# A change to a kernel

A Trainium2 kernel in raw Bass. Each change is traced through the code before it is run; then its result is given, and at the end why.

## The inputs

From the reference program:

~~~python
kernel_name = 'mk_seq_preln_d2_jaxref_r8_1499e8'
~~~

The reference program's inputs, by name, type and shape:

~~~text
L0_attn_hidden_states: float32 [4, 1024, 128]
L0_attn_wq: float32 [128, 128]
L0_attn_bq: float32 [128]
L0_attn_wk: float32 [128, 128]
L0_attn_bk: float32 [128]
L0_attn_wv: float32 [128, 128]
L0_attn_bv: float32 [128]
L0_attn_wo: float32 [128, 128]
L0_attn_bo: float32 [128]
L0_attn_wfq: float32 [128, 128]
L0_attn_bfq: float32 [128]
L0_attn_wfg: float32 [128, 128]
L0_attn_bfg: float32 [128]
L0_attn_up: float32 [16, 1, 8]
L0_attn_uz: float32 [16, 1, 8]
L0_ffn_gate_w: float32 [64, 128]
L0_ffn_gate_b: float32 [64]
L0_ffn_w1: float32 [64, 88, 128]
L0_ffn_w2: float32 [64, 128, 88]
L0_ffn_w3: float32 [64, 88, 128]
L0_ffn_ws1: float32 [176, 128]
L0_ffn_ws2: float32 [128, 176]
L0_ffn_ws3: float32 [176, 128]
L1_attn_ln1_g: float32 [128]
L1_attn_ln1_b: float32 [128]
L1_attn_wq: float32 [128, 128]
L1_attn_wk: float32 [128, 128]
L1_attn_wv: float32 [128, 128]
L1_attn_wo: float32 [128, 128]
L1_attn_bo: float32 [128]
L1_attn_ln2_g: float32 [128]
L1_attn_ln2_b: float32 [128]
L1_attn_w_ff1: float32 [128, 512]
L1_attn_b_ff1: float32 [512]
L1_attn_w_ff2: float32 [512, 128]
L1_attn_b_ff2: float32 [128]
L1_attn_w_d: float32 [128, 128]
L1_attn_b_d: float32 [128]
L1_ffn_router_w: float32 [8, 128]
L1_ffn_gate_w: float32 [8, 128, 256]
L1_ffn_gate_b: float32 [8, 256]
L1_ffn_up_w: float32 [8, 128, 256]
L1_ffn_up_b: float32 [8, 256]
L1_ffn_down_w: float32 [8, 256, 128]
L1_ffn_down_b: float32 [8, 128]
~~~

## The kernel

This version passes the check below. Parts that the changes do not touch are left out, as marked.

~~~python
from contextlib import ExitStack
import concourse.bass as bass
from concourse import mybir
F32 = mybir.dt.float32
F32R = mybir.dt.float32r
BF16 = mybir.dt.bfloat16
I32 = mybir.dt.int32
U32 = mybir.dt.uint32
ALU = mybir.AluOpType
ACT = mybir.ActivationFunctionType
X_AXIS = mybir.AxisListType.X
P = 128
D = 128
B, S = 4, 1024
NT = B * S // P
TB = S // P
H0, DH0 = 16, 8
GH = 4
NG = H0 // GH
R = 32
EPS = 1e-5
START = 1
def stand_alone(eng):
    eng.nop(nofuse=True)
class Steps:
    def __init__(self, eng, sem, base=0, alone=False):
        self.eng, self.sem, self.base, self.alone, self.n = eng, sem, base, alone, 0
    def done(self, ins):
        ins.then_inc(self.sem, 1)
        self.n += 1
    def settle(self):
        self.eng.wait_ge(self.sem, self.base + self.n)
        if self.alone:
            stand_alone(self.eng)
    def do(self, ins):
        self.done(ins)
        self.settle()
def project_batches(nc, t, sem, ps):
    ctx = ExitStack()
    with ctx:
        def sb(name, shape, dt=F32):
            return ctx.enter_context(nc.sbuf_tensor(name, shape, dt))
# ... lines 43 to 62 left out
        X, qkv, gco = t["X"], t["qkv"], t["gco"]
        first_rows, more_rows = sem("p1_first_rows"), sem("p1_more_rows")
        loaded, st_own, own, rst, trd, turned, xts, act, pe = (sem("p1_" + n) for n in (
            "loaded", "stat_steps", "dve_steps", "rstd_ready", "xn_ready", "xn_turned", "xn_copied",
# ... lines 67 to 71 left out
        def _(sp):
            def rows(b, counter):
                sp.dma_start(X[:, b * TB:(b + 1) * TB, :],
                             t["x"][b].rearrange("(t p) d -> p t d", p=P)).then_inc(counter, 16)
            rows(0, first_rows)
            for i, n in enumerate(("wq", "wk", "wv")):
# ... lines 78 to 82 left out
            for i, n in enumerate(("bq", "bk", "bv")):
                sp.dma_start(biases[:, i * D:(i + 1) * D],
                             t[n].partition_broadcast(P)).then_inc(loaded, 16)
            for i, n in enumerate(("bq", "bfq", "bfg", "up", "uz")):
                v = t[n] if n[0] == "b" else t[n].rearrange("h a d -> (h a d)")
                sp.dma_start(cols[:, i:i + 1], v.rearrange("(p a) -> p a", a=1)).then_inc(loaded, 16)
            for b in range(1, B):
# ... lines 90 to 94 left out
        def batches(eng, body):
            body(0, True, False)
            with eng.Fori(1, B - 1) as b:
                body(b, False, False)
            body(B - 1, False, True)
        @block.gpsimd
        def _(pool):
            pool.memset(half[:], -0.5).then_inc(halfs, 1)
            pool.wait_ge(halfs, 1)
            with pool.Fori(0, B) as b:
# ... lines 105 to 114 left out
            pool.wait_ge(halfs, 1 + len(t["cleared"]) + NG + GH)
            pool.wait_ge(evac, TB)
            pool.wait_ge(own, 3 + DVE_STEPS)
            build_rows(pool, t, slice(0, TB), 0, Steps(pool, t["rows_steps"]))
        @block.vector
        def _(dve):
            def statistics(b):
                s = Steps(dve, st_own, b * STAT_STEPS, alone=True)
                for i in range(TB):
                    s.done(dve.bn_stats(stats[:, i, :], X[:, b * TB + i, :]))
                s.settle()
# ... lines 126 to 128 left out
                s.do(dve.tensor_scalar(rstd[:], mv[:, :, 1], EPS, None, ALU.add))
                assert s.n == STAT_STEPS
            def normalise(b):
                dve.wait_ge(rst, b + 1)
                for i in range(TB):
                    last = dve.tensor_scalar(xn[:, i, :], X[:, b * TB + i, :], mv[:, i, 0:1],
                                             rstd[:, i:i + 1], ALU.subtract, ALU.mult)
                last.then_inc(trd, 1)
            def body(b, first, last):
                s = Steps(dve, own, 3 + b * DVE_STEPS, alone=True)
                dve.wait_ge(act, b * ACT_STEPS + 2)
                s.do(dve.reduce_sum(glo[:, 0:1], qT[:], X_AXIS))
# ... lines 141 to 144 left out
                s.do(dve.tensor_tensor(cbias[:, 1:2], ps[6][:, 0:1], cbias[:, 0:1], ALU.add))
                for i in range(TB):
                    dve.wait_ge(tok, b * TB + i + 1)
                    dve.tensor_tensor(qkv[:, b * TB + i, :], ps[4 + i % 2][:, 0:3 * D], biases[:],
                                      ALU.add).then_inc(evac, 1)
# ... lines 150 to 152 left out
                s.do(dve.tensor_scalar(g1[:], ez[:], 1.0, None, ALU.add))
                s.do(dve.reciprocal(g2[:], g1[:, :, 0, :]))
                s.do(dve.tensor_scalar(g2[:], g2[:], float(S), -float(S // 2), ALU.mult, ALU.add))
# ... lines 156 to 160 left out
                assert s.n == DVE_STEPS, s.n
# ... lines 162 to 164 left out
            s0 = Steps(dve, own)
            for i in range(2):
                s0.done(dve.tensor_scalar(upz[:, i, :], hmask[:], cols[:, 3 + i:4 + i], None, ALU.mult))
            s0.do(dve.tensor_tensor(cbias[:, 0:1], cols[:, 1:2], cols[:, 2:3], ALU.add))
            normalise(0)
            dve.wait_ge(more_rows, 16 * (B - 1))
            batches(dve, body)
        @block.scalar
        def _(a):
            a.wait_ge(loaded, N_LOADED)
            def turned_rows(b):
                a.wait_ge(turned, b + 1)
                a.activation(xT[:], t["tp"][:], ACT.Copy).then_inc(xts, 1)
            def body(b, first, last):
                s = Steps(a, act, b * ACT_STEPS)
# ... lines 180 to 192 left out
                assert s.n == ACT_STEPS
# ... lines 194 to 196 left out
            batches(a, body)
        @block.tensor
        def _(e):
# ... lines 200 to 234 left out
            batches(e, body)
POOL_STEPS = 14
def build_rows(pool, t, tiles, g, s):
# ... lines 238 to 240 left out
    part = lambda w: qkv[:, tiles, w * D + g * R:w * D + (g + 1) * R].rearrange("p t (h d) -> p t h d", h=GH)
# ... lines 242 to 245 left out
    s.done(pool.tensor_copy(k[:, :, :, 0:8], part(1)))
    s.done(pool.tensor_copy(q[:, :, :, 24], co(0)))
    s.done(pool.tensor_copy(q[:, :, :, 28], co(1)))
    s.done(pool.tensor_copy(v[:, :, :, 0:DH0], part(2)))
    s.settle()
    s.done(pool.tensor_copy(q[:, :, :, 0:8], tmp))
    s.done(pool.tensor_copy(k[:, :, :, 16:24], f32(k[:, :, :, 0:8])))
    s.done(pool.tensor_tensor(k[:, :, :, 8:16], part(1), f32(k[:, :, :, 0:8]), ALU.subtract))
    s.done(pool.tensor_copy(q[:, :, :, 25], f32(q[:, :, :, 24])))
    s.done(pool.tensor_tensor(q[:, :, :, 26], co(0), f32(q[:, :, :, 24]), ALU.subtract))
    s.settle()
    s.done(pool.tensor_copy(q[:, :, :, 27], f32(q[:, :, :, 26])))
    s.done(pool.tensor_tensor(q[:, :, :, 29], co(1), f32(q[:, :, :, 28]), ALU.subtract))
    s.done(pool.tensor_copy(q[:, :, :, 8:16], f32(q[:, :, :, 0:8])))
    s.done(pool.tensor_tensor(q[:, :, :, 16:24], tmp, f32(q[:, :, :, 0:8]), ALU.subtract))
    assert s.n == POOL_STEPS, s.n
def attention_buffers(t, sb, sem):
    f32 = lambda ap: ap.bitcast(F32)
    t["qrow"] = sb("qrow", [P, TB, GH, R], F32R)
    t["krow"] = sb("krow", [P, TB, GH, R], F32R)
    t["kconst_sb"] = sb("kconst", [P, TB, 8])
    t["scaled"] = sb("scaled", [P, TB, R])
    t["vaug"] = [sb(f"vaug{i}", [P, TB, GH, R]) for i in range(NG)]
    t["zeros"] = sb("zeros", [P, 512])
    t["qscale"] = sb("qscale", [P, TB])
    t["cleared"] = [(f32(t["qrow"][:]), 0.0), (t["qscale"][:], DH0 ** -0.5), (t["zeros"][:], 0.0),
                    *((v[:], 0.0) for v in t["vaug"])]
class Ring:
    BANKS = 3
# ... lines 275 to 295 stand in the diff
        n -= self.BANKS
        while n >= 0 and self.events[n][1] == "-":
            n -= self.BANKS
        return n
def attend(nc, t, sem, ps):
    ctx = ExitStack()
    with ctx:
        def sb(name, shape, dt=F32):
            return ctx.enter_context(nc.sbuf_tensor(name, shape, dt))
        STEPS = 16
        BS = NG * STEPS
# ... lines 307 to 317 stand in the diff
        ctxT = [sb(f"ctxT{i}", [P, QH]) for i in range(2)]
        rden = sb("rden", [P, 2, 4, GH])
        att = t["att"]
        qrow, krow, vaug, zeros = (t[n] for n in ("qrow", "krow", "vaug", "zeros"))
        pool_own = t["rows_steps"]
# ... lines 323 to 331 stand in the diff
            out = []
# ... lines 333 to 339 stand in the diff
            return [(at + 3.2 + 1.5 * i, "QQKK"[i], v, i % 2) for i in range(4)]
        def maxima_turned(v):
            return [(STEPS * v - LEAD + 1.2, "M", v, None)]
        def context_turned(u):
            return [(8 * u + 10.4, "C", u, None)]
        LAST_ROWS = maxima(0, range(STEPS))[-1][3]
        ALL, EARLY, LATE = range(STEPS), range(LEAD), range(LEAD, STEPS)
        FIRST = [(-40 + 0.1 * i, "QQKK"[i], 0, i % 2) for i in range(4)] + maxima(0, ALL)\
            + operands_of(1) + maxima_turned(0) + maxima(1, EARLY)
        def batch_events(first, last):
            out = [] if first else context_turned(-1)
            out += maxima(1, LATE) + maxima_turned(1)
            for g in range(2, NG + 2):
                if g < NG or not last:
                    out += operands_of(g)
            for g in range(2, NG):
                out += maxima(g, ALL) + maxima_turned(g)
            if not last:
                out += maxima(NG, ALL) + maxima_turned(NG) + maxima(NG + 1, EARLY)
            for u in range(2 * NG - 1):
                out += context_turned(u)
            if last:
                out += [(BS + 1, "C", 2 * NG - 1, None)]
            elif not first:
# ... lines 364 to 367 left out
        def ring_of(b, first, last):
            if first:
                return batch0
            if last:
                r = Ring(batch_events(False, False), batch0, b)
                r.events = sorted(batch_events(False, True), key=lambda x: x[0])
                return r
            return Ring(batch_events(False, False), batch0, b)
        for r in (first_ring, batch0, ring_of(1, False, False)):
            assert all(x[1] == "X" for x in r.events[-Ring.BANKS:])
        def batches(eng, body):
            body(0, True, False)
            with eng.Fori(1, B - 1) as b:
                body(b, False, False)
            body(B - 1, False, True)
        @block.sync
        def _(sp):
            rows = t["ybuf"].rearrange("(p n) d -> p (n d)", p=P)
            W = zeros.shape[1]
            PER = ZERO_FILLS // (B * NG)
            assert rows.shape[1] == W * ZERO_FILLS
            with sp.Fori(0, B) as b:
                for u in range(NG):
                    sp.wait_ge(m_copied, b * NG + u + 1)
                    for h in range(GH):
                        sp.dma_start(
                            f32(qT[u][h * R + 30:h * R + 32, :]).rearrange("l (i q) -> l i q", i=TB),
                            f32(mT[u % 2][h * 2 * TB:(h + 1) * 2 * TB, :])).then_inc(m_in, 16)
                    for z in range(PER):
                        sp.dma_start(rows[:, bass.ds(((b * NG + u) * PER + z) * W, W)], zeros[:])\
                            .then_inc(zeroed, 16)
            sp.wait_ge(zeroed, 16 * ZERO_FILLS)
        @block.gpsimd
        def _(pool):
            def build(b, u):
                v = b * NG + u
                s = Steps(pool, pool_own, v * POOL_STEPS, alone=True)
                s.settle()
# ... lines 406 to 417 stand in the diff
                _, kind, u, at = ring.events[n]
                if kind == "-":
                    return
                bank = tp[ring.bank(n)]
                m = ring.before(n)
                if m < 0:
                    if ring.after is not None:
                        e.wait_ge(tp_free, ring.by_dve + (m + 1))
                else:
                    _, was, w, half = ring.events[m]
                    if was in "QK":
# ... lines 429 to 434 stand in the diff
                    e.wait_ge(half_copied, b * 2 * NG + u + 1)
# ... lines 436 to 442 stand in the diff
                    r = slice(h * R, (h + 1) * R)
                    last = e.matmul(bank[:], qT[u % NG][r, i * P:(i + 1) * P],
                                    kT[u % NG][r, c * 512:(c + 1) * 512], start=True, stop=True)
                elif kind == "M":
                    e.wait_ge(dve_own, (b * NG + u + 1) * M_STEPS)
                    stand_alone(e)
                    last = e.transpose(bank[0:GH * 2 * TB, 0:P],
                                       f32(mrow[:]).rearrange("p h l i -> p (h l i)"), t["ident"][:])
                else:
                    e.wait_ge(pool_own, (b * NG + u + 1) * POOL_STEPS)
                    src = {"Q": qrow, "K": krow}[kind]
                    for i in range(4):
                        last = e.transpose(bank[:, i * P:(i + 1) * P],
                                           f32(src[:, 4 * at + i, :, :]).rearrange("p h r -> p (h r)"),
# ... lines 457 to 468 left out
            def values_half(b, k, part, first):
                if first and k < 0:
                    return
                g, hf, kt = k // STEPS % NG, k // 8 % 2, k % 8
                e.wait_ge(p_ready, b * 2 * BS + 2 * k + 2)
                if kt == 0 and part == 0 and (k or not first):
                    e.wait_ge(half_copied, b * 2 * NG + k // 8)
                q = slice(part * QH // 2, (part + 1) * QH // 2)
                for h in range(GH):
                    last = e.matmul(ctxp[h * R:(h + 1) * R, q], vaug[g][:, kt, h, :],
                                    probs[:, (2 * k + h // 2) % SLOTS, h % 2, q],
                                    start=(kt == 0 and part == 0), stop=(kt == 7), skip_group_check=True)
                if part:
                    last.then_inc(pv_done, 1)
            def body(b, first, last):
                ring = ring_of(b, first, last)
                seen = [0]
                def events_to(place):
                    while seen[0] < len(ring.events) and ring.events[seen[0]][0] < place:
                        event(b, ring, seen[0])
                        seen[0] += 1
                for k in range(BS):
                    if k % STEPS == 0:
                        e.wait_ge(m_in, (b * NG + k // STEPS + 1) * 16 * GH)
# ... lines 493 to 498 left out
                    events_to(k + 1)
                    if (k - 1) % 8:
                        values_half(b, k - 1, 0, first)
                if last:
                    values_half(b, BS - 2, 1, first)
                    for part in range(2):
                        values_half(b, BS - 1, part, first)
                    events_to(BS + 2)
            for n in range(len(first_ring.events)):
                event(0, first_ring, n)
            batches(e, body)
        @block.scalar
        def _(a):
            def operands(b, ring, n):
# ... lines 513 to 519 stand in the diff
                else:
                    dst = {"Q": qT, "K": kT}[kind][u % NG]
                    a.activation(dst[:, c * 512:(c + 1) * 512], bank[:], ACT.Copy).then_inc(qk_copied, 1)
            def context(b, u):
                a.wait_ge(pv_done, b * BS + 8 * (u + 1))
# ... lines 525 to 531 stand in the diff
                    if n % 2 == 0 and (k >= 4 or not first):
                        a.wait_ge(pv_done, b * BS + k - 3)
                    a.activation(probs[:, n % SLOTS, :, :], scores[:, n % 2, :, :], ACT.Exp)\
                        .then_inc(p_ready, 1)
                    while turns and ring.events[turns[0]][0] < k + (1 if n % 2 else 0.5):
                        operands(b, ring, turns.pop(0))
                    if n % 2 == 0 and k % 8 == 1 and (k > 1 or not first):
                        context(b, k // 8 - 1)
# ... lines 540 to 546 stand in the diff
        def _(dve):
            def row_maxima(b, u, ring, n):
                dve.wait_ge(tp_free, ring.emptied(n))
# ... lines 550 to 555 stand in the diff
                assert s.n == M_STEPS
            def event(b, ring, n):
                _, kind, u, at = ring.events[n]
                bank = tp[ring.bank(n)]
                if kind == "C":
                    dve.wait_ge(tp_full, ring.full(n))
                    v = bank[:].rearrange("p (i h r) -> p i h r", i=4, h=GH)
                    dve.reciprocal(rden[:, u % 2], v[:, :, :, DH0]).then_inc(dve_c, 1)
                    dve.wait_ge(dve_c, b * 2 * NG + u + 1)
                    g, hf = u // 2 % NG, u % 2
                    tiles = bass.ds(b * TB + (4 * hf if u >= 0 else -4), 4)
                    o = att[:, tiles, g * R:(g + 1) * R].rearrange("p i (h d) -> p i h d", h=GH)
                    dve.tensor_tensor(o, v[:, :, :, 0:DH0],
                                      rden[:, u % 2].unsqueeze(3).broadcast_to([P, 4, GH, DH0]),
                                      ALU.mult).then_inc(tp_free, 1)
                elif kind == "X":
                    dve.wait_ge(tp_full, ring.full(n))
                    h, i, c = at
                    dve.reduce_max(mx[:, h, i, c:c + 1], bank[:], X_AXIS).then_inc(tp_free, 1)
                    if at == LAST_ROWS:
                        row_maxima(b, u, ring, n)
            def body(b, first, last):
                ring = ring_of(b, first, last)
                for n in range(len(ring.events)):
                    event(b, ring, n)
            for n in range(len(first_ring.events)):
                event(0, first_ring, n)
            batches(dve, body)
# ... lines 584 to 588 left out
N_TOK = B * S
def chunks(eng, body):
    body(0, 0, True, False)
    with eng.Fori(0, NC // 2 - 1) as c2:
# ... lines 593 to 595 left out
def normalise_chunk(dve, out, src, mv, c):
    for k in range(CH):
        tile = c * CH + k
        last = dve.tensor_scalar(out[:, k, :], src[:, tile, :], mv[:, 0, bass.ds(tile, 1)],
                                 mv[:, 1, bass.ds(tile, 1)], ALU.subtract, ALU.mult)
    return last
def finish_stats(dve, s, stats, mv, tmp, n):
    s.done(dve.tensor_tensor(mv[:, 0, :], stats[:, :, 1], stats[:, :, 4], ALU.add))
    s.done(dve.tensor_tensor(tmp[:, 0, :], stats[:, :, 1], stats[:, :, 4], ALU.subtract))
    s.do(dve.tensor_tensor(tmp[:, 1, :], stats[:, :, 2], stats[:, :, 5], ALU.add))
    s.done(dve.tensor_scalar(mv[:, 0, :], mv[:, 0, :], 0.5, None, ALU.mult))
    s.done(dve.tensor_scalar(tmp[:, 1, :], tmp[:, 1, :], 1.0 / D, EPS, ALU.mult, ALU.add))
    s.do(dve.scalar_tensor_tensor(out=tmp[:, 0, :], in0=tmp[:, 0, :], scalar=0.25, in1=tmp[:, 0, :],
                                  op0=ALU.mult, op1=ALU.mult))
    s.do(dve.tensor_tensor(mv[:, 1, :], tmp[:, 0, :], tmp[:, 1, :], ALU.add))
STATS_STEPS = 7
def output_projection(nc, t, sem, ps):
    ctx = ExitStack()
    with ctx:
        def sb(name, shape, dt=F32):
            return ctx.enter_context(nc.sbuf_tensor(name, shape, dt))
# ... lines 617 to 620 left out
        X, att, mv = t["X"], t["att"], t["mv"]
        loaded, biased, taken, turned, turned_sb, proj, added, own, varr = (sem("p3_" + n) for n in (
            "loaded", "x_biased", "ctx_taken", "turned", "turned_copied", "projected", "added",
            "dve_steps", "var_ready"))
# ... lines 625 to 633 left out
        def _(pool):
            pool.wait_ge(loaded, 32)
            with pool.Fori(0, NC) as c:
                pool.tensor_tensor(X[:, bass.ds(c * CH, CH), :], X[:, bass.ds(c * CH, CH), :],
                                   bo[:].unsqueeze(1).broadcast_to([P, CH, D]), ALU.add).then_inc(biased, 1)
# ... lines 639 to 642 left out
        def _(a):
            def take(c, i):
                a.activation(ctile[:, i, :, :], att[:, bass.ds(c * CH, CH), :], ACT.Copy).then_inc(taken, 1)
            def body(c, i, first, last):
                if not last:
                    a.wait_ge(turned, START + c)
                    take(c + 1, 1 - i)
                a.wait_ge(turned, START + c + 1)
                a.activation(cT[:, i, :], ps[i][:], ACT.Copy).then_inc(turned_sb, 1)
# ... lines 652 to 661 left out
            def body(c, i, first, last_chunk):
                if not last_chunk:
                    turn(c + 1, 1 - i)
                e.wait_ge(turned_sb, c + 1)
                if not first:
                    e.wait_ge(added, START + c - 1)
                for k in range(CH):
                    last = e.matmul(ps[2 + i][:, k * D:(k + 1) * D], cT[:, i, k * P:(k + 1) * P], wo[:],
                                    start=True, stop=True)
                last.then_inc(proj, 1)
# ... lines 672 to 674 left out
        def _(dve):
            def statistics(c):
                for k in range(CH):
                    dve.bn_stats(stats[:, c * CH + k, :], X[:, c * CH + k, :]).then_inc(t["stat_sem"], 1)
            def body(c, i, first, last):
                dve.wait_ge(proj, c + 1)
                dve.wait_ge(biased, c + 1)
                xc = X[:, bass.ds(c * CH, CH), :]
                dve.tensor_tensor(xc, xc, ps[2 + i][:].rearrange("p (k d) -> p k d", k=CH),
                                  ALU.add).then_inc(added, 1)
                if not first:
                    dve.wait_ge(added, START + c)
                    statistics(c - 1)
# ... lines 688 to 691 left out
            finish_stats(dve, Steps(dve, own), stats, mv, tmp, NT)
def load_weights(sp, w):
    for dst, src in w["transfers"]:
        sp.dma_start(dst, src).then_inc(w["loaded"], 16)
# ... lines 696 to 703 left out
def gate_and_shared(nc, t, sem, ps):
    ctx = ExitStack()
    with ctx:
        def sb(name, shape, dt=F32):
            return ctx.enter_context(nc.sbuf_tensor(name, shape, dt))
# ... lines 709 to 713 left out
        mx, den = sb("gmx", [P, 2, CH]), sb("gden", [P, 2, CH])
# ... lines 715 to 721 left out
        X, mv, keys = t["X"], t["mv"], t["keys"]
        (pool_own, norm, turned, turned_sb, up, sil, hrd, down, gat, ex, own, kt, stored, ysum) = (
            sem("p4_" + n) for n in ("pool_steps", "x_normed", "turned", "turned_copied", "up_done", "silu_done",
                                     "hidden_ready", "down_done", "gate_done", "exp_done", "dve_steps",
# ... lines 726 to 731 left out
        def _(sp):
            for counter in (stored, hrd, ysum, kt, t["keys_in"]):
                sp.sem_inc(counter, START)
            with sp.Fori(0, NC // 2) as c2:
# ... lines 736 to 741 left out
        def _(pool):
# ... lines 743 to 745 left out
            def body(c, i, first, last):
                s = Steps(pool, pool_own, c * POOL_CHUNK, alone=True)
                score = xrow[:, i, :, D:D + E0]
                pool.wait_ge(own, FIRST + c * DVE_STEPS + 4)
                stand_alone(pool)
                s.do(pool.tensor_tensor(score, score, bc(den[:, i, :]), ALU.mult))
                s.do(pool.tensor_tensor(sel[:], score, gb[:].unsqueeze(1).broadcast_to([P, CH, E0]),
                                        ALU.add))
                pool.wait_ge(own, FIRST + c * DVE_STEPS + 6 + 2 * CH)
                stand_alone(pool)
                if not first:
                    pool.wait_ge(kt, START + c)
                    stand_alone(pool)
                s.do(pool.tensor_tensor(keyrow[:], mask[:], bc(tokv[:, bass.ds(c * CH, CH)]), ALU.mult))
                assert s.n == POOL_CHUNK
# ... lines 761 to 766 left out
            def body(c, i, first, last):
                a.wait_ge(up, c + 1)
                a.wait_ge(hrd, START + c)
                a.activation(silu[:], t["bank23"][0:I0, :], ACT.Silu).then_inc(sil, 1)
                if not last:
                    exponentials(c + 1, 1 - i)
# ... lines 773 to 775 left out
        def _(e):
# ... lines 777 to 782 left out
            def gate(c, i, first=False):
                e.wait_ge(turned_sb, c + 1)
                if not first:
                    e.wait_ge(own, FIRST + (c - 1) * DVE_STEPS + 2)
                    stand_alone(e)
# ... lines 788 to 791 left out
            def turn_keys(c):
                e.wait_ge(pool_own, (c + 1) * POOL_CHUNK)
                e.wait_ge(t["keys_in"], START + c)
                stand_alone(e)
# ... lines 796 to 807 left out
            def body(c, i, first, last_chunk):
                e.wait_ge(turned_sb, c + 1)
                e.wait_ge(hrd, START + c)
                for w, bank in ((ws1, 2), (ws3, 4)):
                    for f in range(2):
                        last = e.matmul(ps[bank + f][0:I0, :], w[:, f * I0:(f + 1) * I0], xnT[:, i, :],
                                        start=True, stop=True)
                last.then_inc(up, 1)
                if not last_chunk:
                    turn(c + 1, 1 - i)
                if not first:
                    turn_keys(c - 1)
                    down_rows(c - 1, 1 - i)
                if not last_chunk:
                    gate(c + 1, 1 - i)
                else:
                    turn_keys(c)
                    down_rows(c, i)
# ... lines 826 to 829 left out
        def _(dve):
            Steps(dve, own).do(dve.memset(zero[:], 0.0))
            def bc(ap):
                return ap.unsqueeze(2).broadcast_to([P, CH, E0])
            def normalise(c, i):
                normalise_chunk(dve, xrow[:, i, :, 0:D], X, mv, c).then_inc(norm, 1)
# ... lines 836 to 838 left out
            def logits(c, i):
                s = Steps(dve, own, FIRST + c * DVE_STEPS, alone=True)
                dve.wait_ge(gat, c + 1)
                g = ps[1][:, 0:CH * E0].rearrange("p (k e) -> p k e", k=CH)
                s.do(dve.reduce_max(mx[:, i, :], g, X_AXIS))
                s.do(dve.tensor_tensor(sc[:], g, bc(mx[:, i, :]), ALU.subtract))
            def sums(c, i):
                s = Steps(dve, own, FIRST + c * DVE_STEPS + 2, alone=True)
                dve.wait_ge(ex, c + 1)
                s.do(dve.reduce_sum(den[:, i, :], xrow[:, i, :, D:D + E0], X_AXIS))
                s.done(dve.reciprocal(den[:, i, :], den[:, i, :]))
            def picks(c, i):
                s = Steps(dve, own, FIRST + c * DVE_STEPS + 4, alone=True)
                dve.wait_ge(pool_own, c * POOL_CHUNK + 2)
                stand_alone(dve)
                for k in range(CH):
                    s.done(dve.max(top[:, k, :], sel[:, k, :]))
                s.settle()
# ... lines 857 to 859 left out
            def masks(c, first):
                s = Steps(dve, own, FIRST + c * DVE_STEPS + 5 + 2 * CH, alone=True)
                s.settle()
                if not first:
                    dve.wait_ge(pool_own, c * POOL_CHUNK)
                    stand_alone(dve)
                s.done(dve.tensor_tensor(mask[:], rep[:], sel[:], ALU.not_equal))
            def ranks(c, i):
                s = Steps(dve, own, FIRST + c * DVE_STEPS + 6 + 2 * CH, alone=True)
                s.settle()
                for k in range(CH):
                    s.done(dve.tensor_tensor_scan(xrow[:, i, k, D + E0:ROW], mask[:, k, :], zero[:],
                                                  0.0, ALU.add, ALU.add))
                assert 6 + 2 * CH + s.n == DVE_STEPS
# ... lines 874 to 876 left out
            def finish(c):
# ... lines 878 to 881 left out
                xc = X[:, bass.ds(c * CH, CH), :]
                dve.tensor_tensor(xc, xc, ps[6][:].rearrange("p (k d) -> p k d", k=CH),
                                  ALU.add).then_inc(ysum, 1)
# ... lines 885 to 908 left out
def pick_slots(nc, t, sem, ps):
    ctx = ExitStack()
    with ctx:
        def sb(name, shape, dt=F32):
            return ctx.enter_context(nc.sbuf_tensor(name, shape, dt))
# ... lines 914 to 916 left out
        first = sb("firstk", [P, CAP])
# ... lines 918 to 924 left out
        def _(dve):
            s = Steps(dve, own)
# ... lines 927 to 941 left out
            s.do(dve.tensor_scalar(t["tok"][:], slotv[:], -1.0, float(N_TOK), ALU.mult, ALU.add))
# ... lines 943 to 949 left out
def routed_experts(nc, t, sem, ps):
    ctx = ExitStack()
    with ctx:
        def sb(name, shape, dt=F32):
            return ctx.enter_context(nc.sbuf_tensor(name, shape, dt))
# ... lines 955 to 970 left out
        (ixr, dxr, gth, turned, turned_sb, up, sil, hrd, down, own, sct, freed, yrd) = (
            sem("p6_" + n) for n in (
                "index_ready", "target_ready", "gathered", "turned", "turned_copied", "up_done",
                "silu_done", "hidden_ready", "down_done", "dve_steps", "scattered", "scatter_over",
# ... lines 975 to 978 left out
        def groups(eng, body):
            for g in range(2):
                body(g, g, g, False, 0)
            with eng.Fori(1, NGR // 2 - 1) as g2:
# ... lines 983 to 990 left out
            def body(g, i, before, last, pair):
                if before >= 2:
                    sp.wait_ge(up, START + g - 1)
                sp.dma_start(w1[:, i, :], t["w1T"][:, bass.ds(g * EG * I0, EG * I0)]).then_inc(w13[i], 16)
                sp.dma_start(w3[:, i, :], t["w3T"][:, bass.ds(g * EG * I0, EG * I0)]).then_inc(w13[i], 16)
                if before >= 2:
                    sp.wait_ge(down, START + g - 1)
                sp.dma_start(w2[:, i, :], t["w2T"][:, bass.ds(g * EG * D, EG * D)]).then_inc(wd[i], 16)
            groups(sp, body)
        @block.gpsimd
        def _(pool):
            def gather(g, i, before):
# ... lines 1003 to 1007 left out
                stand_alone(pool)
# ... lines 1009 to 1031 left out
            def body(g, i, before, last, pair):
                if not last:
                    gather(g + 1, 1 - i, before + 1)
                if before:
                    scatter(g - 1, 1 - i, before - 1)
                if last:
                    scatter(g, i, before)
# ... lines 1039 to 1062 left out
            def body(g, i, before, last_group, pair):
                e.wait_ge(turned_sb, g + 1)
                e.wait_ge(w13[i], (pair + 1) * 32)
                e.wait_ge(hrd, START + g)
                for w, bank in ((w1, 1), (w3, 2)):
                    for x in range(EG):
                        last = e.matmul(ps[bank][0:I0, x * CAP:(x + 1) * CAP],
                                        w[:, i, x * I0:(x + 1) * I0], xT[:, x * CAP:(x + 1) * CAP],
                                        start=True, stop=True)
                last.then_inc(up, 1)
                if before:
                    down_rows(g - 1, 1 - i, pair if i else pair - 1)
                if last_group:
                    down_rows(g, i, pair)
                else:
                    turn(g + 1, 1 - i)
# ... lines 1079 to 1112 left out
            def body(g, i, before, last, pair):
                dve.wait_ge(sil, g + 1)
                dve.tensor_tensor(hid[:, i, :], silu[:], ps[2][0:I0, :], ALU.mult).then_inc(hrd, 1)
                if before:
                    results(g - 1, 1 - i)
                if last:
                    results(g, i)
                else:
                    addresses(g + 1, 1 - i, before + 1)
                    turned_rows(g + 1)
# ... lines 1123 to 1155 left out
def combine(nc, t, sem, ps):
    ctx = ExitStack()
    with ctx:
        def sb(name, shape, dt=F32):
            return ctx.enter_context(nc.sbuf_tensor(name, shape, dt))
# ... lines 1161 to 1164 left out
        X, XO, mv = t["X"], t["XO"], t["mv"]
# ... lines 1166 to 1190 left out
        def _(dve):
            def statistics(src, c, done):
                for k in range(CH):
                    dve.bn_stats(stats[:, c * CH + k, :], src[:, c * CH + k, :]).then_inc(done, 1)
            def add(c, i, count, first=False):
                dve.wait_ge(ld[i], count)
# ... lines 1197 to 1205 left out
                dve.tensor_tensor(xc, xc, ysum[:, i % 2, :, :], ALU.add).then_inc(added, 1)
# ... lines 1207 to 1216 left out
            def normalise(c):
                normalise_chunk(dve, XO[:, bass.ds(c * CH, CH), :], X, mv, c).then_inc(nrm, 1)
# ... lines 1219 to 1237 left out
def linear_attention(nc, t, sem, ps):
    ctx = ExitStack()
    with ctx:
        def sb(name, shape, dt=F32):
            return ctx.enter_context(nc.sbuf_tensor(name, shape, dt))
# ... lines 1243 to 1271 left out
        def batches(eng, body):
            body(0, True, False)
            with eng.Fori(1, B - 1) as b:
                body(b, False, False)
            body(B - 1, False, True)
# ... lines 1277 to 1343 left out
            def body(b, first, last):
                project(b * CB, 0)
                turn(b * CB + 1, 1)
                if not first:
                    turn_q(b * CB - 1)
                    turn_k(b - 1)
                    context(b - 1)
                project(b * CB + 1, 1)
                if not first:
                    apply(b - 1)
                if not last:
                    turn(b * CB + 2, 0)
                turn_q(b * CB)
                if not first:
                    output(b - 1)
# ... lines 1359 to 1366 left out
        def _(a):
# ... lines 1368 to 1372 left out
            def copy_k(c):
                a.wait_ge(kmm, c + 1)
                a.activation(kT[:, bass.ds(c * W, W)], ps[1][:], ACT.Copy).then_inc(k_copied, 1)
# ... lines 1376 to 1383 left out
            def copy_q(c):
                a.wait_ge(q_turned, c + 1)
                a.activation(qT[:, bass.ds(c * W, W)], ps[4][:], ACT.Copy).then_inc(q_copied, 1)
# ... lines 1387 to 1394 left out
            def copy_applied(b):
                a.wait_ge(applied, b + 1)
                a.activation(aT[:], t["bank67"], ACT.Copy).then_inc(a_copied, 1)
            def body(b, first, last):
                if not first:
                    exp_k(b - 1)
                copy_k(b * CB)
                copy_h(b * CB + 1, 1)
                if not first:
                    copy_q(b * CB - 1)
                    copy_exp_k(b - 1)
                values_and_exp_q(b * CB)
                copy_k(b * CB + 1)
                if not first:
                    copy_applied(b - 1)
                if not last:
                    copy_h(b * CB + 2, 0)
                values_and_exp_q(b * CB + 1)
                copy_q(b * CB)
# ... lines 1414 to 1420 left out
        def _(dve):
# ... lines 1422 to 1460 left out
            def add(b):
                dve.wait_ge(projected, b + 1)
                dve.wait_ge(biased, b + 1)
                for c in range(CB):
                    xc = XO[:, bass.ds(b * TB + c * CH, CH), :]
                    dve.tensor_tensor(xc, xc, ps[6 + c][:].rearrange("p (k d) -> p k d", k=CH),
                                      ALU.add).then_inc(added, 1)
# ... lines 1468 to 1470 left out
            def body(b, first, last):
                if not first:
                    maxima_k(b - 1)
                less_maxima(b * CB)
                if not last:
                    dve.wait_ge(turned, b * CB + 1)
                    normalise(b * CB + 2, 0)
                softmax_q(b * CB, first)
                if not first:
                    context(b - 1)
                less_maxima(b * CB + 1)
                if not last:
                    dve.wait_ge(turned, b * CB + 2)
                    normalise(b * CB + 3, 1)
                softmax_q(b * CB + 1)
                if not first:
                    add(b - 1)
# ... lines 1488 to 1508 left out
def feed_forward(nc, t, sem, ps):
    ctx = ExitStack()
    with ctx:
        def sb(name, shape, dt=F32):
            return ctx.enter_context(nc.sbuf_tensor(name, shape, dt))
# ... lines 1514 to 1522 left out
        X, XO, mv = t["X"], t["XO"], t["mv"]
# ... lines 1524 to 1535 left out
        def _(pool):
# ... lines 1537 to 1541 left out
            def body(c, i, first, last):
                cs = bass.ds(c * CH, CH)
                pool.wait_ge(ysum, START + c)
                pool.tensor_tensor(yb[:, i, :, :], XO[:, cs, :],
                                   bf2[:].unsqueeze(1).broadcast_to([P, CH, D]), ALU.add).then_inc(yb_r, 1)
                pool.tensor_tensor(X[:, cs, :], X[:, cs, :],
                                   bd[:].unsqueeze(1).broadcast_to([P, CH, D]), ALU.add).then_inc(xb_r, 1)
                if not first:
                    rstd(c - 1)
                if last:
                    rstd(c)
# ... lines 1553 to 1583 left out
            def body(c, i, first, last):
                e.wait_ge(hts, c + 1)
                for n in range(NF):
                    if not first:
                        e.wait_ge(gl, START + (c - 1) * NF + n + 1)
                    e.matmul(ps[1 + n][:], wf1[:, n * P:(n + 1) * P], hT[:, i, :], start=True,
                             stop=True).then_inc(f1, 1)
                following = lambda: None if last else turn(c + 1, 1 - i)
                if first:
                    following()
                else:
                    back(c - 1, 1 - i, following)
                if last:
                    back(c, i)
# ... lines 1598 to 1600 left out
        def _(a):
# ... lines 1602 to 1606 left out
            def turned_sums(c):
                a.wait_ge(yturned, START + c + 1)
                a.activation(yT[:], ps[6][:], ACT.Copy).then_inc(yts, 1)
            def body(c, i, first, last):
                if not first:
                    a.wait_ge(f2, START + c - 1)
                for n in range(NF):
                    a.wait_ge(f1, c * NF + n + 1)
                    a.activation(f[:, i, n, :], ps[1 + n][:], ACT.Gelu_apprx_tanh,
                                 bias=bf1[:, n:n + 1]).then_inc(gl, 1)
                if not last:
                    turned_rows(c + 1, 1 - i)
                if not first:
                    turned_sums(c - 1)
                if last:
                    turned_sums(c)
# ... lines 1623 to 1625 left out
        def _(dve):
# ... lines 1627 to 1630 left out
            def back(c, i):
# ... lines 1632 to 1634 left out
                dve.tensor_tensor(y[:], ps[5][:].rearrange("p (k d) -> p k d", k=CH), yb[:, i, :, :],
                                  ALU.add).then_inc(ysum, 1)
# ... lines 1637 to 1639 left out
                dve.tensor_tensor(xc, xc, ps[7][:].rearrange("p (k d) -> p k d", k=CH),
                                  ALU.add).then_inc(xs, 1)
                dve.wait_ge(xs, START + c + 1)
                for k in range(CH):
                    dve.bn_stats(stats[:, c * CH + k, :], X[:, c * CH + k, :]).then_inc(stat, 1)
# ... lines 1645 to 1648 left out
            def body(c, i, first, last):
                if not last:
                    normalise(c + 1, 1 - i, fresh=first)
                if not first:
                    back(c - 1, 1 - i)
                if last:
                    back(c, i)
# ... lines 1656 to 1665 left out
def experts_of_two(nc, t, sem, ps):
    ctx = ExitStack()
    with ctx:
        def sb(name, shape, dt=F32):
            return ctx.enter_context(nc.sbuf_tensor(name, shape, dt))
# ... lines 1671 to 1679 left out
        prob, mx, pw = sb("prob7", [P, CH, E1]), sb("mx7", [P, CH]), sb("pw7", [P, 2, CH, E1])
# ... lines 1681 to 1684 left out
        X, mv = t["X"], t["mv"]
# ... lines 1686 to 1777 left out
        def _(a):
            a.wait_ge(ld, LOADED)
            def turned_rows(c, i):
                a.wait_ge(turned, START + c + 1)
                a.wait_ge(rt, START + c)
                a.activation(xT[:], ps[0][:], ACT.Copy).then_inc(xts, 1)
                a.activation(xh[:, i, :], ps[0][:], ACT.Copy).then_inc(xts, 1)
# ... lines 1785 to 1787 left out
            def body(c, i, first, last_chunk):
                for u in range(UN):
                    a.wait_ge(gu, c * UN + u + 1)
                    a.wait_ge(hd, START + c * UN + max(u - 1, 0))
                    a.activation(sil[:, u % 2, :], ps[2 + 2 * (u % 2)][:], ACT.Silu,
                                 bias=bg[:, u // NF, u % NF:u % NF + 1]).then_inc(sl, 1)
                    if first and u == 0:
                        exponentials(c)
                    if not last_chunk:
                        if u == (4 if first else 2):
                            turned_rows(c + 1, 1 - i)
                        elif u == 7:
                            exponentials(c + 1)
# ... lines 1801 to 1803 left out
        def _(dve):
# ... lines 1805 to 1807 left out
            def route(c, i, u, first=False):
                at = {1: 0, 4: 0, 6: 0, 9: 2, 10: 5, 11: 5 + CH, 12: 7 + CH, 13: 8 + 2 * CH}
                s = Steps(dve, own, c * DVE_STEPS + at.get(u, 0), alone=True)
                if u == 1:
                    if not first:
                        dve.wait_ge(turned, START + c)
                    normalise_chunk(dve, xf, X, mv, c).then_inc(nrm, 1)
# ... lines 1815 to 1848 left out
                elif u == 15:
# ... lines 1850 to 1852 left out
                    dve.tensor_tensor(acc[:, i, :, :], X[:, bass.ds(c * CH, CH), :],
                                      ps[0][:].rearrange("p (k d) -> p k d", k=CH),
                                      ALU.add).then_inc(ini, 1)
            def add_expert(c, i, x):
                dve.wait_ge(dn, c * E1 + x + 1)
                for k in range(CH):
# ... lines 1859 to 1862 left out
                    dve.scalar_tensor_tensor(out=acc[:, i, k, :], in0=ps[7][:, k * D:(k + 1) * D],
                                             scalar=pw[:, i, k, x:x + 1], in1=acc[:, i, k, :],
                                             op0=ALU.mult, op1=ALU.add).then_inc(ac, 1)
            def body(c, i, first, last_chunk):
                for x in range(E1):
                    for n in range(NF):
                        u = x * NF + n
                        dve.wait_ge(sl, c * UN + u + 1)
                        dve.scalar_tensor_tensor(out=hid[:, x % 2, n, :], in0=ps[3 + 2 * (u % 2)][:],
                                                 scalar=bu[:, x, n:n + 1], in1=sil[:, u % 2, :],
                                                 op0=ALU.add, op1=ALU.mult).then_inc(hd, 1)
# ... lines 1874 to 1889 left out
        def sb(name, shape, dt=F32, c=ctx):
            return c.enter_context(nc.sbuf_tensor(name, shape, dt))
        def sem(name):
            return ctx.enter_context(nc.semaphore(name))
# ... lines 1894 to 1900 left out
        t["X"] = sb("X", [P, NT, D])
# ... lines 1902 to 1941 left out
def constants(np):
# ... lines 1943 to 1946 left out
    part = np.arange(P)
# ... lines 1948 to 1990 left out
~~~

## The check

Each version is built for the chip and then run in the instruction-level simulator with its race detector on. The run must end, and the outputs must be finite and agree with the reference within bounds. A version can fail by a data race, a semaphore race, a deadlock, NaN or inf, wrong values, a read of memory that it has not written, or a refusal by the build. The simulator fills memory that was never written with NaN and refuses most reads of bytes that still belong to an earlier tile.

## Change 1, to the kernel above

~~~diff
--- before.py
+++ after.py
@@ -275,21 +275,23 @@
     def __init__(self, events, after=None, b=None):
         self.events, self.after = sorted(events, key=lambda x: x[0]), after
         if after is None:
-            self.at = self.filled = self.by_dve = 0
+            self.at = self.filled = self.by_dve = self.copied = 0
         elif b is None:
-            self.at, self.filled = after.at + len(after.events), after.filled + after.count("QKMXC")
+            self.at, self.filled = after.at + len(after.events), after.filled + after.count("QKMXYC")
             self.by_dve = after.by_dve + after.count("XC")
+            self.copied = after.copied + after.count("Y")
         else:
             assert len(self.events) % self.BANKS == 0
             self.at = after.at + len(after.events)
-            self.filled = (b - 1) * self.count("QKMXC") + (after.filled + after.count("QKMXC"))
+            self.filled = (b - 1) * self.count("QKMXYC") + (after.filled + after.count("QKMXYC"))
             self.by_dve = (b - 1) * self.count("XC") + (after.by_dve + after.count("XC"))
+            self.copied = (b - 1) * self.count("Y") + (after.copied + after.count("Y"))
     def count(self, kinds, n=None):
         return sum(x[1] in kinds for x in self.events[:n])
     def bank(self, n):
         return (self.at + n) % self.BANKS
     def full(self, n):
-        return self.filled + self.count("QKMXC", n + 1)
+        return self.filled + self.count("QKMXYC", n + 1)
     def emptied(self, n):
         return self.by_dve + self.count("XC", n + 1)
     def before(self, n):
@@ -307,11 +309,14 @@
         QH = S // 2
         LEAD = 3
         SLOTS = 8
-        M_STEPS = 3
+        M_STEPS = 4
+        YS, YG, TREE = 6, 3, 4
         ZERO_FILLS = 48
         qT = [sb(f"aqT{i}", [P, S], F32R) for i in range(NG)]
         kT = [sb(f"akT{i}", [P, S], F32R) for i in range(NG)]
         probs = sb("probs", [P, SLOTS, 2, QH])
+        ycopy, ytree = sb("ycopy", [P, 2, YG, 512]), sb("ytree", [P, YG, 256])
+        ymax = sb("ymax", [P, YS, 32])
         mx, rowmax = sb("mx", [P, GH, TB, 2]), sb("rowmax", [P, GH, TB])
         mrow = sb("mrow", [P, GH, 2, TB], F32R)
         mT = [sb(f"mT{i}", [GH * 2 * TB, P], F32R) for i in range(2)]
@@ -323,9 +328,10 @@
         scores, ctxp, tp = t["scores"], ps[4], [ps[5], ps[6], ps[7]]
         f32 = lambda ap: ap.bitcast(F32)
         (s_ready, p_ready, pv_done, half_copied, tp_full, tp_free, qk_copied, m_copied, m_in, dve_own, dve_c,
-         zeroed) = (sem("p2_" + n) for n in (
+         zeroed, y_copied, halved) = (sem("p2_" + n) for n in (
              "scores_ready", "probs_ready", "pv_done", "half_copied", "tp_full", "tp_free", "operands_copied",
-             "maxima_copied", "maxima_in", "dve_steps", "den_ready", "rows_zeroed"))
+             "maxima_copied", "maxima_in", "dve_steps", "den_ready", "rows_zeroed", "rows_copied",
+             "halved"))
         block = ctx.enter_context(nc.Block())
         def maxima(v, steps):
             lo = STEPS * (v - 1) - LEAD
@@ -333,7 +339,8 @@
             for j in range(GH * TB * 2):
                 k, r = divmod(j, 4)
                 if k in steps:
-                    out.append((lo + k + (0.1, 0.2, 0.6, 0.7)[r], "X", v, ((2, 3, 0, 1)[r], k // 2, k % 2)))
+                    kind = "Y" if r == 0 and k % 2 == 0 and k < 2 * YS else "X"
+                    out.append((lo + k + (0.1, 0.2, 0.6, 0.7)[r], kind, v, ((2, 3, 0, 1)[r], k // 2, k % 2)))
             return out
         def operands_of(v):
             at = STEPS * (v - 2)
@@ -406,12 +413,37 @@
                 pool.wait_ge(qk_copied, v * 4)
                 stand_alone(pool)
                 build_rows(pool, t, bass.ds(b * TB, TB), u, s)
-            for u in range(1, NG):
-                build(0, u)
-            with pool.Fori(1, B) as b:
+            def halve(b, u, part, fresh):
+                v = b * NG + u
+                s = Steps(pool, halved, (v * 2 + part) * TREE, alone=True)
+                s.settle()
+                pool.wait_ge(y_copied, v * YS + (part + 1) * YG)
+                stand_alone(pool)
+                last = ycopy[:, part]
+                for width in (256, 128, 64):
+                    s.do(pool.tensor_tensor(ytree[:, :, 0:width], last[:, :, 0:width],
+                                            last[:, :, width:2 * width], ALU.max))
+                    last = ytree
+                if not fresh:
+                    pool.wait_ge(dve_own, (v - 1) * M_STEPS + 1)
+                    stand_alone(pool)
+                s.done(pool.tensor_tensor(ymax[:, part * YG:(part + 1) * YG, :], last[:, :, 0:32],
+                                          last[:, :, 32:64], ALU.max))
+                assert s.n == TREE
+            def body(b, first, last):
                 for u in range(NG):
-                    pool.wait_ge(pv_done, (b * NG + u - NG + 1) * STEPS)
-                    build(b, u)
+                    halve(b, u, 0, first and u == 0)
+                    if not last or u + 2 < NG:
+                        if u + 2 < NG:
+                            nb, nu = b, u + 2
+                        else:
+                            nb, nu = b + 1, u + 2 - NG
+                        if not first or nu < u:
+                            pool.wait_ge(pv_done, (nb * NG + nu - NG + 1) * STEPS)
+                        build(nb, nu)
+                    halve(b, u, 1, first and u == 0)
+            build(0, 1)
+            batches(pool, body)
         @block.tensor
         def _(e):
             def event(b, ring, n):
@@ -429,6 +461,8 @@
                         e.wait_ge(qk_copied, (b * NG + w) * 4 + (2 if was == "K" else 0) + half + 1)
                     elif was == "M":
                         e.wait_ge(m_copied, b * NG + w + 1)
+                    elif was == "Y":
+                        e.wait_ge(y_copied, ring.copied + ring.count("Y", m + 1))
                     else:
                         e.wait_ge(tp_free, ring.emptied(m))
                 if kind == "C":
@@ -436,7 +470,7 @@
                     for i in range(4):
                         last = e.transpose(bank[:, i * P:(i + 1) * P], ctxT[u % 2][:, i * P:(i + 1) * P],
                                            t["ident"][:])
-                elif kind == "X":
+                elif kind in "XY":
                     h, i, c = at
                     if (h, i, c) == (2, 0, 0):
                         e.wait_ge(qk_copied, (b * NG + u) * 4 + 4)
@@ -513,7 +547,12 @@
                 _, kind, u, c = ring.events[n]
                 bank = tp[ring.bank(n)]
                 a.wait_ge(tp_full, ring.full(n))
-                if kind == "M":
+                if kind == "Y":
+                    i = c[1]
+                    if ring.after is not None:
+                        a.wait_ge(halved, ((b * NG + u - 1) * 2 + i // YG) * TREE + 1)
+                    a.activation(ycopy[:, i // YG, i % YG, :], bank[:], ACT.Copy).then_inc(y_copied, 1)
+                elif kind == "M":
                     if ring.after is not None and (ring is not batch0 or u >= 2):
                         a.wait_ge(m_in, (b * NG + u - 1) * 16 * GH)
                     a.activation(mT[u % 2][:], bank[0:GH * 2 * TB, 0:P], ACT.Copy).then_inc(m_copied, 1)
@@ -525,7 +564,7 @@
                 a.activation(ctxT[u % 2][:], ctxp[:], ACT.Copy).then_inc(half_copied, 1)
             def body(b, first, last):
                 ring = ring_of(b, first, last)
-                turns = [n for n, x in enumerate(ring.events) if x[1] in "QKM"]
+                turns = [n for n, x in enumerate(ring.events) if x[1] in "QKMY"]
                 for n in range(2 * BS):
                     k = n // 2
                     a.wait_ge(s_ready, b * 2 * BS + n + 1)
@@ -540,7 +579,7 @@
                 if last:
                     context(b, 2 * NG - 1)
             for n, x in enumerate(first_ring.events):
-                if x[1] in "QKM":
+                if x[1] in "QKMY":
                     operands(0, first_ring, n)
             batches(a, body)
         @block.vector
@@ -550,6 +589,8 @@
                 if ring.after is not None:
                     dve.wait_ge(m_copied, b * NG + u)
                 s = Steps(dve, dve_own, (b * NG + u) * M_STEPS)
+                dve.wait_ge(halved, (b * NG + u + 1) * 2 * TREE)
+                s.do(dve.reduce_max(mx[:, 2, 0:YS, 0], ymax[:], X_AXIS))
                 s.do(dve.tensor_tensor(rowmax[:], mx[:, :, :, 0], mx[:, :, :, 1], ALU.max))
                 s.do(dve.tensor_copy(mrow[:, :, 0, :], rowmax[:]))
                 s.done(dve.tensor_tensor(mrow[:, :, 1, :], rowmax[:], f32(mrow[:, :, 0, :]), ALU.subtract))
~~~

### Trace

1. The diff, hunk by hunk.
- `Ring`: new `copied` base; "Y" joins `QKMXYC` for `full`; `emptied` still counts `XC`.
- Buffers: `M_STEPS` 3 to 4; `YS, YG, TREE = 6, 3, 4`; new `ycopy` [P,2,3,512], `ytree` [P,3,256], `ymax` [P,6,32].
- Semaphores `y_copied` and `halved` are added.
- `maxima`: r == 0, even k < 12 becomes "Y", that is at = (2, i, 0) for i = 0..5.
- Pool: `halve` is added, and the builds are restaged in `body`.
- PE: bank reuse after "Y" waits `y_copied`; "XY" share the matmul branch.
- ScalarE: "Y" copies a bank of `tp` to `ycopy`; the turn lists take "Y".
- DVE: `row_maxima` waits `halved` and reduces `ymax` into `mx[:, 2, 0:YS, 0]`.

2. Counts. The first ring has 6 Y of v=0 and 2 of v=1 (k=0 and k=2), 8 in all. Batch 0 has 4 (k=4,6,8,10 of v=1), then 6 each for v=2, 3 and 4, then 2 for v=5: 24. `copied` for batch b is (b-1)*24 + 8 + 24, which is 32 at b=1. The total before v=5's first Y of batch 0 is 30 = 5*6, so the Pool threshold `v * YS + (part + 1) * YG` fits. Only kinds change, so ring lengths keep their remainder by 3. The last three events stay X: in the first ring Y lies at -0.9, and -0.8, -0.4, -0.3 are X. The last ring's bases are computed before its events are replaced. These counts close.

3. Does `row_maxima` still cover `mx`? Y events skip `mx[:, 2, 0..5, 0]`, and the new reduce of [P,6,32] over its last axis fills those six. `s.do` makes the next DVE instruction wait on it. PE's M wait uses `(b * NG + u + 1) * M_STEPS`, and the steps are four: reduce, max, copy, subtract. The values agree.

4. The Pool tree. Step 1 reads `last[:, :, 0:256]` and `[256:512]` of `ycopy[:, part]` and writes `ytree`; steps 2 and 3 write over exactly their first input. Step 4 reads 0:32 and 32:64 into `ymax`. Each of the first three is `s.do`; the next `halve` begins with `s.settle()`, so `ytree` is not overwritten early. All operands are SBUF, which GpSimd may use; no PSUM operand goes to Pool, as the Trainium skill's PSUM page requires. `ymax` reuse waits `dve_own >= (v-1)*4 + 1`, the completion of the DVE reduce of v-1. For v=0 there is no earlier reader, and `fresh` is true only there.

5. Can Pool and DVE lock each other? In the first ring DVE stops in `row_maxima(0,0)` for `halved >= 8`. Pool runs `build(0,1)`, `halve(0,0,0)`, `build(0,2)`, `halve(0,0,1)`. `build(0,2)` needs `qk_copied >= 8`; the operands of v=1 lie at -12.8 to -8.3. `halve(0,0,1)` needs `y_copied >= 6`; i=5 lies at -19+10+0.1 = -8.9. The last X of v=0 lies at -3.3, so both are met earlier. For v=1, `build(0,3)` needs `qk_copied >= 12`, operands at 3.2 to 7.7, and row maxima come at 12.7. For v=2, `build(1,0)` needs `pv_done >= 16`, met after step 15's values, before row maxima at 28.7. Each later v shifts this by 16. The last batch builds only u=0 and u=1's targets 2 and 3. No cycle appears.

6. Who protects `ycopy` from ScalarE's next copy? The line is `if ring.after is not None: a.wait_ge(halved, ((b * NG + u - 1) * 2 + i // YG) * TREE + 1)`. In a batch ring v=2, part 0 waits 9, the first step of `halve(0,1,0)`, which is the reader of the old data. That closes for rings with an `after`.

7. Is the skip harmless in `first_ring`? That ring holds `maxima(0, ALL)` and also `maxima(1, EARLY)`. With EARLY = range(3) it has Y(u=1, i=0) at -3+0+0.1 = -2.9 and Y(u=1, i=1) at -0.9. Each writes `ycopy[:, 0, 0]` or `ycopy[:, 0, 1]`, read for v=0 by step 1 of `halve(0,0,0)`. The constructor's `if after is None` branch marks the ring that starts at 0, and batch 0 needs its base from that ring, so these events run without the wait.

8. Is Y(1, i=0) ordered some other way? ScalarE waits only `tp_full >= ring.full(n)`. PE, for this event, waits for the bank's previous user. The sorted order ends v=0 with X at -3.9, -3.8, -3.4, -3.3, so the event three back is X at -3.8. PE therefore waits `tp_free` from that reduce. DVE issues it before the -3.3 event, and only after that event's reduce does `if at == LAST_ROWS: row_maxima(...)` wait on `halved`. PE also waits `qk_copied >= 8` for (2,0,0), given by ScalarE. The u=1 operand events waited `pool_own >= 28`, which proves `build(0,1)` finished, but `halve(0,0,0)` comes after that build on Pool. `build(0,2)`, which would prove step 1 done, is awaited only by batch events at 3.2 and later. No chain leads from `halved >= 1` to this copy.

9. And Y(1, i=1) at -0.9? The events are Y -2.9, X -2.8, X -2.4, X -2.3, then X -1.9, which reuses the bank of X -2.8. DVE reduces X -2.8 after `row_maxima(0,0)`, hence after `halved >= 8`. So PE's -1.9 event, and everything after it, is ordered. The exposure is exactly one copy, 2 KiB per partition of `ycopy[:, 0, 0, :]`.

10. Does engine order help? Pool and ScalarE are separate instruction streams, and the Trainium skill's architecture overview says they synchronize only through semaphores. `halve(0,0,0)` may have had time since -12.8 to finish its first step, but elapsed time is not an order.

11. Remaining places. The in-flight `ycopy` write before Pool's read is covered by `y_copied` increments attached to the activations. PE's reuse of a Y bank waits for that copy's completion, by step 2's counts. Growth is 12288 + 3072 + 768 = 16128 bytes per partition; the whole total cannot be formed because allocation lines are left out. `first_ring`'s own construction line is also left out.

12. Weighing: the only fault found is the unordered overwrite of `ycopy[:, 0, 0, :]` by ScalarE's Y(u=1, i=0) against Pool's first tree step of v=0. Values may well come out right on the likely timing, but the race detector should report the missing order. Space is the lesser risk. The forecast is a data race.

Verdict before the run: it fails with a data race (chance of passing: 12 in 100).

### Result

The version was refused by the build.

~~~text
AssertionError: tensor_tensor on nc.gpsimd: max with in0 dt.float32, in1 dt.float32 and out dt.float32 has no Pool-engine datapath: with a floating-point out the Pool engine runs only pow, or add, subtract and mult on floating-point inputs (neuron-cc: NCC_IBIR766 "the Pool engine only supports pow/add/subtract/mult for float TensorTensor", or NCC_IXCG966 / NCC_IXCG083 when in0 is a 32- or 64-bit integer); use nc.vector.tensor_tensor
  line 446, in _: batches(pool, body)
  line 386, in batches: body(0, True, False)
  line 435, in body: halve(b, u, 0, first and u == 0)
  line 424, in halve: s.do(pool.tensor_tensor(ytree[:, :, 0:width], last[:, :, 0:width],
~~~

## Trying a fix

The build says that `tensor_tensor` on the Pool engine has no float32 `max`: with a float output it runs only pow, add, subtract and mult. `body(0, True, False)` calls `halve(0, 0, 0)`, whose first tree instruction is `pool.tensor_tensor(..., ALU.max)`; the added `halve` set it off, and its last instruction, into `ymax`, makes the same slip. A repair must form the maximum from permitted operations. max(a, b) = b + max(a - b, 0) needs a subtract, a clamp against a constant and an add, so the tree stays on Pool, whereas `nc.vector` would undo the offload. Each half then takes 12 steps, and `ycopy` is read until step 3, so ScalarE's release moves from 1 to 3. The unordered copy of trace steps 7 and 8 would show next and needs its wait.

~~~diff
--- before.py
+++ after.py
@@ -311,5 +311,5 @@
         SLOTS = 8
         M_STEPS = 4
-        YS, YG, TREE = 6, 3, 4
+        YS, YG, TREE = 6, 3, 12
         ZERO_FILLS = 48
         qT = [sb(f"aqT{i}", [P, S], F32R) for i in range(NG)]
@@ -421,13 +421,16 @@
                 stand_alone(pool)
                 last = ycopy[:, part]
-                for width in (256, 128, 64):
-                    s.do(pool.tensor_tensor(ytree[:, :, 0:width], last[:, :, 0:width],
-                                            last[:, :, width:2 * width], ALU.max))
+                for width in (256, 128, 64, 32):
+                    over = ytree[:, :, 0:width]
+                    other = last[:, :, width:2 * width]
+                    s.do(pool.tensor_tensor(over, last[:, :, 0:width], other, ALU.subtract))
+                    s.do(pool.tensor_scalar(over, over, 0.0, None, ALU.max))
+                    if width > 32:
+                        s.do(pool.tensor_tensor(over, over, other, ALU.add))
                     last = ytree
                 if not fresh:
                     pool.wait_ge(dve_own, (v - 1) * M_STEPS + 1)
                     stand_alone(pool)
-                s.done(pool.tensor_tensor(ymax[:, part * YG:(part + 1) * YG, :], last[:, :, 0:32],
-                                          last[:, :, 32:64], ALU.max))
+                s.done(pool.tensor_tensor(ymax[:, part * YG:(part + 1) * YG, :], over, other, ALU.add))
                 assert s.n == TREE
             def body(b, first, last):
@@ -550,6 +553,6 @@
                 if kind == "Y":
                     i = c[1]
-                    if ring.after is not None:
-                        a.wait_ge(halved, ((b * NG + u - 1) * 2 + i // YG) * TREE + 1)
+                    if ring.after is not None or u > 0:
+                        a.wait_ge(halved, ((b * NG + u - 1) * 2 + i // YG) * TREE + 3)
                     a.activation(ycopy[:, i // YG, i % YG, :], bank[:], ACT.Copy).then_inc(y_copied, 1)
                 elif kind == "M":
~~~

Pool's `tensor_tensor` now only subtracts and adds; three levels of three steps plus three final ones make 12, and the DVE threshold follows `TREE`. In the first ring `Y` of u=1 waits for count 3, reachable because `halve(0, 0, 0)` needs only three earlier copies and `build(0, 1)`. Rounding can move a maximum slightly, which likely cancels in the normalised softmax. The main risk is the build refusing `max` in Pool's `tensor_scalar`; space for 16128 more bytes is second. Chance of passing: 66 in 100.

The patched version passed the check.

The run confirms that the build accepts `ALU.max` in Pool's `tensor_scalar`, and that the check passes with 12 steps per half; the patched version was not run on a chip. The patch cures the refusal and keeps the offload, at the cost of maxima that may now round and of twelve Pool instructions per half in place of four. The added `u > 0` wait closes an order missing in the code, but no run tested it alone.

## Why change 1 failed

The refusing rule comes from the build's message and goes by operation and dtype: a float `tensor_tensor` on Pool has no maximum, wherever its operands lie. `sb` defaults to `dt=F32`, so `ycopy`, `ytree` and `ymax` all fall under it. Before the change nothing broke the rule, since that version passes the build; DVE took every row maximum with `reduce_max` straight from the bank. No semaphore value or schedule matters to the refusal.

On a chip. The build refuses this version, so no program exists and nothing reaches a chip.

The trace in hindsight. Step 4 went wrong. It quoted the tree's operands and passed them with "All operands are SBUF, which GpSimd may use". That tests the memory and leaves out the pair of operation and dtype. Step 12 then ranked only a race and space. The printed code held a warning: the Pool `tensor_tensor` calls printed in the passing kernel use add, subtract and mult, while elementwise `ALU.max` stands on `dve`. `ALU.max` on float32 in `pool.tensor_tensor` was therefore new among the printed lines.

The race of steps 7 to 10 was never reached, so no run shows it. By the code it appears real: ScalarE's first copy for `u` = 1 in `first_ring` skips the wait on `halved`, and no other printed wait orders it after Pool's read. This rests on `first_ring` having no `after`, which is inferred, because the line that builds it is left out. The patched version waits there too, under `if ring.after is not None or u > 0:`, and its `+ 3` covers the third step of the tree, the last reader of `ycopy`.

To carry over. When a change moves elementwise work to the Pool engine, check each new instruction's kind and operation together with its dtypes, not only its memory: a `tensor_tensor` there with a floating-point output takes only pow, or add, subtract and mult on floating-point inputs, so `ALU.max` is refused, while the patch's float `tensor_scalar` with `ALU.max` was accepted. A refusal at build time comes before any race.
